# A change to a kernel

A Trainium2 kernel in raw Bass. Each change is traced through the code before it is run; then its result is given, and at the end why.

## The inputs

The reference program's inputs, by name, type and shape:

~~~text
x: float32 [2, 512, 128]
ctx_1024: float32 [2, 77, 128]
mask_BxS2_ik0: int32 [2, 77]
L0_xattn_Wq: float32 [128, 128]
L0_xattn_Wk: float32 [128, 128]
L0_xattn_Wv: float32 [128, 128]
L0_xattn_Wo: float32 [128, 128]
L0_ffn_ln1_w: float32 [128]
L0_ffn_ln1_b: float32 [128]
L0_ffn_q_w: float32 [128, 128]
L0_ffn_q_b: float32 [128]
L0_ffn_k_w: float32 [128, 128]
L0_ffn_k_b: float32 [128]
L0_ffn_v_w: float32 [128, 128]
L0_ffn_v_b: float32 [128]
L0_ffn_o_w: float32 [128, 128]
L0_ffn_o_b: float32 [128]
L0_ffn_ln2_w: float32 [128]
L0_ffn_ln2_b: float32 [128]
L0_ffn_router_w: float32 [128, 16]
L0_ffn_fc1_w: float32 [16, 128, 512]
L0_ffn_fc1_b: float32 [16, 512]
L0_ffn_fc2_w: float32 [16, 512, 128]
L0_ffn_fc2_b: float32 [16, 128]
L1_xattn_Wq: float32 [128, 512]
L1_xattn_Wk: float32 [128, 512]
L1_xattn_Wv: float32 [128, 512]
L1_xattn_Wo: float32 [512, 128]
L1_xattn_bo: float32 [128]
L1_ffn_Wqkv: float32 [384, 128]
L1_ffn_bqkv: float32 [384]
L1_ffn_Wo: float32 [128, 128]
L1_ffn_bo: float32 [128]
L1_ffn_g1: float32 [128]
L1_ffn_be1: float32 [128]
L1_ffn_g2: float32 [128]
L1_ffn_be2: float32 [128]
L1_ffn_Wg: float32 [8, 128]
L1_ffn_W1: float32 [8, 128, 512]
L1_ffn_b1: float32 [8, 512]
L1_ffn_W2: float32 [8, 512, 128]
L1_ffn_b2: float32 [8, 128]
L2_xattn_Wq: float32 [1024, 128]
L2_xattn_Wk: float32 [1024, 128]
L2_xattn_Wv: float32 [1024, 128]
L2_xattn_Wu: float32 [128, 1024]
L2_xattn_bu: float32 [128]
L2_xattn_qn_w: float32 [64]
L2_xattn_qn_b: float32 [64]
L2_xattn_kn_w: float32 [64]
L2_xattn_kn_b: float32 [64]
L2_ffn_norm1_w: float32 [128]
L2_ffn_norm2_w: float32 [128]
L2_ffn_wq: float32 [128, 128]
L2_ffn_wk: float32 [128, 128]
L2_ffn_wv: float32 [128, 128]
L2_ffn_wo: float32 [128, 128]
L2_ffn_router_w: float32 [128, 8]
L2_ffn_sh_gate: float32 [128, 256]
L2_ffn_sh_up: float32 [128, 256]
L2_ffn_sh_down: float32 [256, 128]
L2_ffn_e_gate: float32 [8, 128, 256]
L2_ffn_e_up: float32 [8, 128, 256]
L2_ffn_e_down: float32 [8, 256, 128]
L3_xattn_Wq: float32 [1024, 128]
L3_xattn_Wk: float32 [1024, 128]
L3_xattn_Wv: float32 [1024, 128]
L3_xattn_Wo: float32 [128, 1024]
L3_xattn_bo: float32 [128]
L3_ffn_gate_v: float32 [8, 128]
L3_ffn_gate_g: float32 [8]
L3_ffn_gate_b: float32 [8]
L3_ffn_w1_v: float32 [8, 512, 128]
L3_ffn_w1_g: float32 [8, 512]
L3_ffn_b1: float32 [8, 512]
L3_ffn_w2_v: float32 [8, 128, 512]
L3_ffn_w2_g: float32 [8, 128]
L3_ffn_b2: float32 [8, 128]
~~~

## The kernel

This version passes the check below. Parts that the changes do not touch are left out, as marked.

~~~python
from contextlib import ExitStack
import numpy as np
import concourse.bass as bass
from concourse import mybir
ALU = mybir.AluOpType
ACT = mybir.ActivationFunctionType
F32 = mybir.dt.float32
BF16 = mybir.dt.bfloat16
I32 = mybir.dt.int32
AX_X = mybir.AxisListType.X
P = 128
B = 2
S = 512
TB = S // P
NT = B * TB
KV = 77
BANK = 512
# ... lines 18 to 25 left out
    dict(G=1, H=16, dh=8, mask=True, qk_norm=False, bias=False),
    dict(G=4, H=8, dh=64, mask=False, qk_norm=False, bias=True),
    dict(G=8, H=16, dh=64, mask=False, qk_norm=True, bias=True),
    dict(G=8, H=16, dh=64, mask=False, qk_norm=False, bias=True),
]
MOE = [
    dict(E=16, C=4, act=ACT.Gelu, W=1028),
    dict(E=8, C=4, act=ACT.Relu, W=1028),
    dict(E=8, C=2, act=ACT.Silu, W=768),
    dict(E=8, C=4, act=ACT.Silu, W=1028),
]
CAPACITY = 2 * -(-B * S // 16)
E0 = 16
SLOTS = E0 * CAPACITY
TILES1 = B * S // P + 8 - 1
ROWS_OUT = B * S + TILES1 * P
# ... lines 42 to 124 left out
def expert_layout(inp):
    up = lambda w: w
    down = lambda w: w.reshape(w.shape[0], -1, P, P).transpose(0, 2, 1, 3).reshape(w.shape[0], P, -1)
    bias = lambda v: v.reshape(v.shape[0], 4, P).transpose(0, 2, 1)
# ... lines 129 to 143 left out
def program(nc, x, mask, packed, experts, rows, zeros, out, answers, sorted_out, tokens_in, parts_q, parts_k, at):
    ctx = ExitStack()
    with ctx:
        def sb(name, shape, dt=F32):
            return ctx.enter_context(nc.sbuf_tensor(name, shape, dt))
# ... lines 149 to 162 left out
        wexp = sb("wexp", [P, 2, 1028])
# ... lines 164 to 168 left out
        small = sb("small", [P, 4, 64])
# ... lines 170 to 173 left out
        tile_e = sb("tile_e", [P, 24], I32)
# ... lines 175 to 181 left out
        def bank(n, lo, hi, rows=P):
            return psum[0:rows, n * BANK + lo:n * BANK + hi]
        def take(sizes):
            views, a = {}, 0
            for name, n in sizes.items():
                views[name] = arena[:, a:a + n]
                a += n
            assert a <= ARENA, a
            return views
        def two(v):
            return v.rearrange("p (j n) -> p j n", j=2)
        X = take(dict(qT=8192, E=4 * CHUNKED, PT=3 * CHUNKED, sq=2048, xn=NT * P))
        X2 = take(dict(qT=8192, qn=4096, qsq=4096, kn=2048, gap=768, E=4 * CHUNKED, PT=3 * CHUNKED))
# ... lines 195 to 206 left out
        U = take(dict(P=16 * S, q=8 * S, k=8 * S, v0=TB * HS * 32, top=32, mp=48, rest=16, xn=S, lg=NT * 16, gap=32,
# ... lines 208 to 217 left out
        spare = wexp[:, :, :].rearrange("p s n -> p (s n)")
# ... lines 219 to 222 left out
        H = take(dict(qkv=NT * 384, prod=4 * S, sc=128, cc=NT * P))
        M = take(dict(h=2 * 2048, s=2048, w2n=1024, s2=8 * P, diag=8 * P, gv=P, gwT=8, ga=P, gb=P, gc=P,
                      m12=256, pre=256, tot=16, mk=256, gT=NT * P, gates=NT * 16))
        logits, xn_moe = U["lg"], values_out_all[:, 1280:1280 + NT * P]
# ... lines 227 to 229 left out
        s1_all, s2_col = n_sum[:, 0:32], n_sum[:, 32:40]
        hT, sg, w2n = two(M["h"]), two(M["s"]), two(M["w2n"])
        D = take(dict(past_M=12032, w=2 * 1028, xin=4 * P, xe=2 * P, h=2 * 512, y=4 * P, back=16 * P, loc=256, slot=64))
        ranks, row_sums = D["xin"][:, 0:P], D["xin"][:, 2 * P:2 * P + 64]
# ... lines 234 to 239 stand in the diff
        in_held = [sem(f"in_held{n}") for n in range(5)]
        dve_step, pool_step = sems("dve_step pool_step")
        x_stat, x_rstd, x_xn, x_xTp, x_xT = sems("x_stat x_rstd x_xn x_xTp x_xT")
        kn_ps, kn_ok, kT_ps, k_ps, v_ps, k_own, v_own = sems("kn_ps kn_ok kT_ps k_ps v_ps k_own v_own")
# ... lines 244 to 259 left out
        m_stat, m_rstd, m_xn, m_xTp, m_xT, lg_ps, lg_ok = sems("m_stat m_rstd m_xn m_xTp m_xT lg_ps lg_ok")
# ... lines 261 to 266 left out
        w0_in = [sem(f"w0_in{n}") for n in range(4)]
        d_stored = [sem(f"d_stored{n}") for n in range(4)]
        d_back = [sem(f"d_back{n}") for n in range(4)]
        slots_ok, d_hot = sems("slots_ok d_hot")
        d_T, d_xe, d_H, d_h, d_O, d_y, d_done = sems("d_T d_xe d_H d_h d_O d_y d_done")
        f_stat, f_rstd, f_done = sems("f_stat f_rstd f_done")
        cleared, tiles_ok, sent = sems("cleared tiles_ok sent")
        q_in = [sem(f"q_in{n}") for n in range(4)]
        t1_e, t1_p, t1_av = sems("t1_e t1_p t1_av")
        block = ctx.enter_context(nc.Block())
        def tile(i, j):
            return bass.ds(i * P + j * S, P)
# ... lines 279 to 286 left out
            def then(self, instruction):
                self.n += 1
                instruction.then_inc(self.sem, 1)
                at = self.base + self.n
                self.eng.wait_ge(self.sem, at if self.i is None else self.i * self.per + at)
        AFTER0, HELD0, STORED0, BACK0 = E0, 2 + E0, 16 * (1 + E0 // 4), 16 * 4
# ... lines 293 to 331 left out
        def block_done(eng, n):
            if n == 0:
                eng.wait_ge(in_x, 16)
            elif n % 2:
# ... lines 336 to 472 left out
        def _(sp):
            sp.dma_start(x_res[:, :].rearrange("p (t d) -> p t d", d=P),
                         x.rearrange("(t p) d -> p t d", p=P)).then_inc(in_x, 16)
            first = 0
            for n, end in enumerate(ends):
                sp.dma_start(held[:, first:end], packed[:, first:end]).then_inc(in_held[n], 16)
                first = end
                if n == 0:
                    sp.dma_start(mask_i[:, :, :], mask).then_inc(in_mask, 16)
            def load(l, e, side):
                W = MOE[l]["W"]
                src = experts[l].rearrange("e p n -> p e n")[:, bass.ds(e, 1), :]
                sp.dma_start(wexp[:, side:side + 1, 0:W], src).then_inc(w_in[side], 16)
            def load0(e, side):
                src = experts[0].rearrange("e p n -> p e n")[:, bass.ds(e, 1), :]
                sp.dma_start(W0[side].unsqueeze(1), src).then_inc(w0_in[side], 16)
            def store_answer(e, side):
                sp.wait_ge(d_y, e + 3)
                dst = answers.rearrange("(e p) d -> p e d", p=P)[:, bass.ds(e, 1), :]
                sp.dma_start(dst, D["y"][:, side * P:(side + 1) * P].unsqueeze(1)).then_inc(d_stored[side], 16)
            def load_ahead(e, side):
                sp.wait_ge(d_O, e + 1)
                load0(e + 4, side)
            def store_split(u, b):
                q_rows = parts_q[u, b].rearrange("(p n) t -> p n t", n=3)
                first = 2 * (B * u + b) + 1
                for n, (k_ready, k_at, q_ready, q_at) in enumerate(((hi_ok, first, hi_ok, first + 1),
                                                                    (k_split, first, q_split, first),
                                                                    (k_split, first + 1, q_split, first + 1))):
                    sp.wait_ge(k_ready, k_at)
                    sp.dma_start(parts_k[u, b, n].rearrange("(p n) t -> p n t", n=3),
                                 k_parts[:, n, :].unsqueeze(1).broadcast_to([P, 3, S])).then_inc(part_out[b], 16)
                    sp.wait_ge(q_ready, q_at)
                    sp.dma_start(q_rows[:, n, :], q_parts[:, n, :]).then_inc(part_out[b], 16)
            def load_group(u, x):
                b, g = divmod(x, 4)
                if x >= 4:
                    sp.wait_ge(ut_ps, t_count(u, "keys", 8 * (x - 4) + 7, 1))
                for n in range(3):
                    rows = slice(24 * n, 24 * n + 24)
                    sp.dma_start(k_ring[rows, x % 4, :, :],
                                 parts_k[u, b, n].rearrange("(h e) t -> e h t", e=24)[:, 4 * g:4 * g + 4, :])\
                      .then_inc(rep_in[x % 4], 16)
                    sp.dma_start(q_ring[rows, x % 4, :, :],
                                 parts_q[u, b].rearrange("(h e) t -> e h t", e=24)[:, 4 * g:4 * g + 4, :])\
                      .then_inc(rep_in[x % 4], 16)
            def load_top(u, x):
                sp.wait_ge(ut_ok, t_count(u, "top", x))
                for j in range(4):
                    sp.dma_start(q_ring[ROWS:ROWS + 3, x % 4, j, :], top_row[3 * j:3 * j + 3, x % 2, :]).then_inc(top_in[x % 2], 16)
            def selfattn(u):
                store_split(u, 0)
                sp.wait_ge(ones_set, u + 1)
                split_stored(sp, u, 0)
                for x in range(4):
                    load_group(u, x)
                for x in range(GROUPS):
                    load_top(u, x)
                    if x == 1:
                        store_split(u, 1)
                        split_stored(sp, u, 1)
# ... lines 534 to 542 left out
            sp.wait_ge(uo_ps, 4 * 2 * GROUPS)
            for side in range(2, 4):
                load0(side, side)
            for e in range(8):
                sp.dma_start(rows3[:, e, :], rows[e]).then_inc(n_in, 16)
            sp.dma_start(tokens_in[B * S:ROWS_OUT, :], zeros).then_inc(cleared, 16)
            with sp.Fori(0, E0 // 4 - 1) as i:
                for k in range(4):
                    load_ahead(i * 4 + k, k)
                    store_answer(i * 4 + k, k)
# ... lines 553 to 575 stand in the diff
                n = MOE[l]["E"] + (l == 2)
                sp.wait_ge(ye_ps, 2 + KB[l])
                if l == 2:
                    selfattn(1)
# ... lines 580 to 582 left out
                with sp.Fori(0, (n - 2) // 2) as i:
                    for side in range(2):
                        sp.wait_ge(ye_ps, i * 4 + (2 + KB[l] + 2 * side + 2))
                        load(l, i * 2 + (side + 2), side)
                if n % 2:
                    sp.wait_ge(ye_ps, 2 + KB[l] + 2 * (n - 2))
                    load(l, n - 1, 0)
            block_done(sp, 8)
            sp.dma_start(out.rearrange("(t p) d -> p t d", p=P),
                         x_res[:, :].rearrange("p (t d) -> p t d", d=P)).then_inc(stored, 16)
            sp.wait_ge(stored, 16)
        @block.gpsimd
        def _(pool):
# ... lines 596 to 599 left out
            def rsqrt(dst, src, ready, at, done):
                pool.wait_ge(ready, at)
                n = src.shape[-1]
                pool.tensor_tensor(dst, src, half[0:src.shape[0], 0:n], ALU.pow).then_inc(done, 1)
# ... lines 604 to 634 left out
            def inverse_norms():
                pool.wait_ge(n_max, 1)
                for v in (s1_all[:, 0:16], s1_all[:, 16:32], s2_col):
                    pool.tensor_tensor(v, v, half[:, 0:v.shape[-1]], ALU.pow).then_inc(n_inv, 1)
            def xattn(l):
                L = XATTN[l]
                all_tokens(x_stat, l + 1, x_rstd)
                if L["bias"]:
# ... lines 643 to 652 left out
                for n in range(HALVES[l]):
# ... lines 654 to 664 left out
                    inv = small[:, n % 4, 16:24].unsqueeze(2).broadcast_to([P, 8, KV])
# ... lines 666 to 690 left out
            def queues():
                pool.wait_ge(slots_ok, 1)
                for side in range(4):
                    pool.wait_ge(d_stored[side], 16 * (1 + E0 // 4))
                for g, n in returns():
                    pool.indirect_dma_start(
                        D["back"][:, n * P:(n + 1) * P], None, answers,
                        bass.IndirectOffsetOnAxis(ap=slot_i[:, n:n + 1], axis=0))\
# ... lines 699 to 721 stand in the diff
                gv = small[0:8, 0, 33:34]
                step.then(pool.tensor_tensor(gv, gv, half[0:8, 0:1], ALU.pow))
                pool.tensor_tensor(gv, gv, w("m3_gate_g"), ALU.mult).then_inc(n_pow, 1)
            def row_norms3():
# ... lines 726 to 729 left out
            def experts3():
                pool.wait_ge(n_s2, 2)
                with pool.Fori(0, 4) as i:
                    for side in range(2):
                        pool.wait_ge(w_in[side], i * 16 + 16 * (WB[3][side] + 1))
                        carry(5 + side)
                        pool.tensor_copy(s1_now[:, side, :], s1_all[:, bass.ds(i * 8 + side * 4, 4)])
                        pool.tensor_tensor(w2n[:, side, :].rearrange("p (c d) -> p c d", d=P),
                                           wexp[:, side, 512:1024].rearrange("p (c d) -> p c d", d=P),
                                           M["s2"][:, bass.ds(i * 256 + side * P, P)].unsqueeze(1).broadcast_to([P, 4, P]),
                                           ALU.mult).then_inc(w2n_ok, 1)
            for l in range(4):
# ... lines 742 to 744 left out
                elif l != 3:
# ... lines 746 to 750 left out
                elif l == 1:
# ... lines 752 to 756 left out
                elif l == 3:
# ... lines 758 to 761 left out
        def _(act):
# ... lines 763 to 946 left out
            def gating(l):
                E_ = MOE[l]["E"]
# ... lines 949 to 961 left out
            def turned_gates(l):
                E_ = MOE[l]["E"]
                act.wait_ge(gT_ps, [1, 2, 0, 3][l])
                act.activation(gatesT[0:E_, :], psum[0:E_, GB[l] * BANK:(GB[l] + 2) * BANK], ACT.Copy).then_inc(gT_ok, 1)
            def experts(l):
                m = MOE[l]
                n, func = m["E"], m["act"]
                def hidden(e, side, b):
# ... lines 970 to 975 left out
                    for c in range(4):
# ... lines 977 to 979 left out
                        kw = dict(bias=wexp[:, side, 1024 + c:1025 + c])
# ... lines 981 to 999 left out
                if l == 2:
                    for b in range(B):
                        hidden(n, 0, b)
# ... lines 1003 to 1017 stand in the diff
                block_done(act, 7)
                act.activation(M["gv"][0:8, :], w("m3_gate_v"), ACT.Square, accum_out=small[0:8, 0, 32:33]).then_inc(n_gv, 1)
                act.wait_ge(n_gvT, 1)
                act.activation(M["gwT"], bank(7, 0, 8), ACT.Copy).then_inc(n_gv, 1)
# ... lines 1022 to 1025 left out
            def experts0():
                def activate(e, side, i):
                    act.wait_ge(d_H, e + 1)
                    act.wait_ge(w0_in[side], i * 16 + 16)
                    for c in range(4):
                        last = act.activation(D["h"][:, side % 2 * BANK + c * P:side % 2 * BANK + (c + 1) * P],
                                              bank(2 + side % 2, c * P, (c + 1) * P), ACT.Gelu,
                                              bias=W0[side][:, 1024 + c:1025 + c])
                    last.then_inc(d_h, 1)
                act.preload_act_table(ACT.Gelu)
                def gates_turned(e, side, i):
                    if isinstance(e, int) and e == E0 - 3:
# ... lines 1038 to 1043 left out
            for l in range(4):
# ... lines 1045 to 1047 left out
                elif l == 3:
# ... lines 1049 to 1056 left out
                elif l == 1:
                    experts1()
                else:
                    experts(l)
        @block.vector
        def _(dve):
# ... lines 1063 to 1065 left out
            dve.sem_inc(d_xe, 2)
            dve.sem_inc(x_done, 2)
            dve.sem_inc(d_y, 2)
# ... lines 1069 to 1075 left out
            def carry(j):
                dve.memset(small[:, j, 63:64], 0.0)
# ... lines 1078 to 1113 left out
            def centre_weights():
                held_in(dve, 3)
                for v in (by_head(w("x2_wq")), by_head(w("x2_wk"))):
                    step.then(dve.tensor_reduce(small[:, 1, 0:16], v, AX_X, ALU.add))
                    step.then(dve.tensor_scalar(small[:, 1, 16:32], small[:, 1, 0:16], 1.0 / 64, None, ALU.mult))
                    step.then(dve.tensor_tensor(v, v, small[:, 1, 16:32].unsqueeze(2).broadcast_to([P, 16, 64]),
                                                ALU.subtract))
                dve.memset(small[:, 1, 63:64], 0.0).then_inc(centred, 1)
# ... lines 1122 to 1173 left out
            def xattn(l):
# ... lines 1175 to 1198 left out
                if L["qk_norm"]:
# ... lines 1200 to 1202 left out
                    dve.wait_ge(x_xTp, 2 * l + 2)
# ... lines 1204 to 1292 left out
            def selfattn(u):
# ... lines 1294 to 1302 left out
                def normalise(x):
# ... lines 1304 to 1306 left out
                    inv = small[:, 2 + x % 2, 0:16].rearrange("p (t j) -> p t j", t=TB).unsqueeze(3)
# ... lines 1308 to 1311 left out
                def projected(b):
                    r_, x_ = (v[:, b * S:(b + 1) * S] for v in (r_res, x_res))
                    dve.wait_ge(us_ps, s_count(u, "project", b))
                    dve.tensor_tensor(r_, r_, bank(s_bank("project", b), 0, BANK), ALU.add).then_inc(us_ok, 1)
                    dve.wait_ge(us_ok, s_count(u, "project", b))
                    if u == 0:
                        step.then(dve.tensor_tensor(tiles(r_), tiles(r_), wide(w("s0_o_b")), ALU.add))
                    dve.tensor_tensor(x_, x_, r_, ALU.add)
# ... lines 1320 to 1323 left out
                def routed(b):
                    E_ = MOE[l]["E"]
                    dve.wait_ge(us_ps, s_count(u, "router", b))
                    dve.tensor_copy(logits[:, b * TB * E_:(b + 1) * TB * E_], bank(s_bank("router", b), 0, TB * E_))\
# ... lines 1328 to 1353 left out
            def experts_input(l, src):
# ... lines 1355 to 1363 left out
                E_ = MOE[l]["E"]
                dve.wait_ge(lg_ps, l // 2 + 1)
                src = bank(XT[l] + 2, 0, NT * E_)
                if l == 3:
                    dve.tensor_tensor(logits[:, 0:NT * E_].rearrange("p (t e) -> p t e", e=E_),
# ... lines 1369 to 1375 stand in the diff
                norms3()
                experts_input(l, x_res)
            def two_token():
                held_in(dve, 2)
                sc = H["sc"]
                heads = lambda v: v.rearrange("p (n d) -> p n d", d=32)
                qkv = H["qkv"].rearrange("p (b t n) -> p b t n", b=B, t=TB)
                prod = H["prod"].rearrange("p (q k n) -> p q k n", q=B, k=B)
# ... lines 1384 to 1389 stand in the diff
                    last = dve.tensor_tensor(qkv[:, b], raw, w("h_bqkv").unsqueeze(1).broadcast_to([P, TB, 384]), ALU.add)
                step.then(last)
                for j in range(B):
                    for k in range(B):
# ... lines 1394 to 1412 left out
                for b in range(B):
                    r_ = r_res[:, b * S:(b + 1) * S]
                    dve.wait_ge(t_y, b + 1)
                    step.then(dve.tensor_tensor(r_, r_, bank(2 + b, 0, BANK), ALU.add))
                    step.then(dve.tensor_tensor(tiles(r_), tiles(r_), wide(w("h_bo")), ALU.add))
                moments(r_res, m_stat)
                experts_input(1, r_res)
            def norms3():
                dve.wait_ge(n_gv, 1)
                dve.tensor_scalar(small[0:8, 0, 33:34], small[0:8, 0, 32:33], 1e-24, None, ALU.max).then_inc(n_max, 1)
                dve.wait_ge(n_pow, 1)
                dve.tensor_scalar(M["gv"][0:8, :], w("m3_gate_v"), small[0:8, 0, 33:34], None, ALU.mult).then_inc(n_pow, 1)
            def norm_rows3():
                dve.wait_ge(n_ok, 1)
                for n in range(2):
                    for e in range(4 * n, 4 * n + 4):
                        last = dve.tensor_scalar(M["diag"][:, e * P:(e + 1) * P], w("ident"), s2_col[:, e:e + 1], None, ALU.mult)
                    last.then_inc(n_diag, 1)
            def top_mask(dst, src, n, shape):
                bc = lambda v: v.unsqueeze(2).broadcast_to(shape)
                best = small[:, 0, 0:NT] if n == 0 else small[:, 0, 8:16]
                first = small[:, 0, 16:24]
                step.then(dve.tensor_reduce(best, src, AX_X, ALU.max))
                step.then(dve.tensor_tensor(dst, src, bc(best), ALU.is_equal))
                step.then(dve.tensor_tensor(dst, dst, w("firstness", 0, shape[2]).unsqueeze(1).broadcast_to(shape), ALU.mult))
                step.then(dve.tensor_reduce(first, dst, AX_X, ALU.max))
                step.then(dve.tensor_tensor(dst, dst, bc(first), ALU.is_equal))
            def gating(l):
                E_ = MOE[l]["E"]
                shape = [P, NT, E_]
                n = NT * E_
                bc = lambda v: v.unsqueeze(2).broadcast_to(shape)
                t3 = lambda v: v[:, 0:n].rearrange("p (t e) -> p t e", e=E_)
                LG, ga, gb, gc = t3(logits), t3(M["ga"]), t3(M["gb"]), t3(M["gc"])
                G_ = gates[:, :, 0:E_]
                total = small[:, 0, 24:32]
                if l == 3:
                    dve.wait_ge(lg_ok, 2)
                    top_mask(ga, LG, 0, shape)
                    step.then(dve.scalar_tensor_tensor(M["gc"][:, 0:n], M["ga"][:, 0:n], FMIN, logits[:, 0:n], ALU.mult, ALU.add))
                    top_mask(gb, gc, 1, shape)
                    dve.tensor_tensor(G_, ga, gb, ALU.add).then_inc(gate_ok, 1)
                else:
                    m1, m2 = (M["m12"][:, k * n:k * n + n] for k in range(2))
                    top_mask(t3(m1), LG, 0, shape)
                    step.then(dve.scalar_tensor_tensor(M["gc"][:, 0:n], m1, FMIN, logits[:, 0:n], ALU.mult, ALU.add))
                    top_mask(t3(m2), gc, 1, shape)
                    dve.tensor_tensor(gc, LG, bc(small[:, 0, 0:NT]), ALU.subtract).then_inc(g_sub, 1)
# ... lines 1461 to 1464 left out
                if l == 0:
# ... lines 1466 to 1473 left out
                    step.then(dve.tensor_tensor(D["loc"], bank(0, 0, 2 * n), M["mk"], ALU.mult))
                    step.then(dve.tensor_tensor(ranks, D["loc"][:, 0:n], D["loc"][:, n:2 * n], ALU.add))
                    return
                if l == 2:
                    step.then(dve.tensor_reduce(small[:, 0, 0:NT], gc, AX_X, ALU.max))
                    dve.tensor_tensor(gc, gc, bc(small[:, 0, 0:NT]), ALU.subtract).then_inc(g_sub, 1)
# ... lines 1480 to 1486 left out
                if l != 2:
                    add_biases(l)
            def places_in_tiles(n):
                at, first = Z["at"][:, 0:n], Z["first"][:, 0:n]
                slot = small[:, 0, 48:48 + n]
# ... lines 1492 to 1505 left out
            def places1():
                n, E_ = NT * 8, 8
                shape = [P, NT, E_]
                t3 = lambda v: v[:, 0:n].rearrange("p (t e) -> p t e", e=E_)
                e8 = lambda v: v.rearrange("p (e k) -> p e k", k=8)
                square = [P, 8, 8]
                m, pre, ga = t3(M["m12"]), t3(M["pre"]), t3(M["ga"])
# ... lines 1513 to 1519 stand in the diff
                dve.tensor_tensor(M["tot"][:, 0:E_], pre[:, NT - 1, :], m[:, NT - 1, :], ALU.add).then_inc(g_m, 1)
                dve.tensor_copy(gates[:, :, 0:E_], m).then_inc(gate_ok, 1)
                dve.wait_ge(g_loc, 2)
# ... lines 1523 to 1528 left out
                step.then(dve.tensor_tensor(ga, t3(bank(0, 0, n)), start.unsqueeze(1).broadcast_to(shape), ALU.add))
                step.then(dve.tensor_tensor(ga, ga, m, ALU.mult))
                step.then(dve.tensor_reduce(small[:, 0, 48:56], ga, AX_X, ALU.add))
# ... lines 1532 to 1538 left out
                dve.tensor_tensor(row_i[:, 0:24], row, off, ALU.add).then_inc(slots_ok, 1)
                step.then(dve.tensor_tensor(e8(M["mk"][:, 128:192]), e8(w("r_within")), each, ALU.mult))
                step.then(dve.tensor_reduce(ended, e8(M["mk"][:, 128:192]), AX_X, ALU.add))
                past = M["h"][:, 2048:2240].rearrange("p (j e) -> p j e", e=8)
# ... lines 1543 to 1574 stand in the diff
                dve.wait_ge(gate_ok, [1, 2, 0, 3][l])
                dve.tensor_tensor(acc[:, :], acc[:, :], psum[:, BB[l] * BANK:(BB[l] + 2) * BANK], ALU.add).then_inc(b2_ok, 1)
                dve.wait_ge(b2_ok, [1, 2, 0, 3][l])
            def gates0():
                E_ = E0
                n = NT * E_
                shape = [P, NT, E_]
                bc = lambda v: v.unsqueeze(2).broadcast_to(shape)
                ga = M["ga"][:, 0:n].rearrange("p (t e) -> p t e", e=E_)
                G_ = gates[:, :, 0:E_]
                total = small[:, 0, 24:32]
                q3 = lambda v: v.rearrange("p (n e) -> p n e", e=E_)
                place = D["slot"][:, 0:16]
                step.then(dve.tensor_tensor(q3(M["pre"]), q3(M["mk"]),
                                            w("queue").unsqueeze(1).broadcast_to([P, 2 * NT, E_]), ALU.mult))
                step.then(dve.tensor_tensor(M["pre"], M["pre"], D["loc"], ALU.add))
                step.then(dve.tensor_reduce(place, q3(M["pre"]), AX_X, ALU.add))
                dve.tensor_copy(slot_i[:, 0:16], place).then_inc(slots_ok, 1)
# ... lines 1593 to 1603 left out
                step.then(dve.tensor_reduce(D["slot"][:, 48:64], q3(M["mk"]), AX_X, ALU.add))
            def experts(l):
# ... lines 1606 to 1617 left out
                def gather(e, side, b):
                    dve.wait_ge(ye_ps, e * 2 + (2 + KB[l] + b + 1))
                    dve.wait_ge(acc_ok, e * 2 + (2 + KB[l] + b - 1))
                    for t in range(TB):
                        a = acc[:, b * S + t * P:b * S + t * P + P]
                        last = dve.scalar_tensor_tensor(a, bank(4 + b, t * P, t * P + P),
                                                        gflat[:, bass.ds(e + (b * TB + t) * 16, 1)], a, ALU.mult, ALU.add)
# ... lines 1625 to 1630 left out
            def experts0():
                def features(e, side, i):
                    dve.wait_ge(d_T, e + 1)
                    dve.tensor_scalar(D["xe"][:, side % 2 * P:(side % 2 + 1) * P], bank(side % 2, 0, P),
                                      w("s0_ln2_w"), w("s0_ln2_b"), ALU.mult, ALU.add).then_inc(d_xe, 1)
                def answer(e, side, i):
                    dve.wait_ge(d_O, e + 1)
                    dve.wait_ge(d_stored[side], i * 16 + 16)
                    dve.tensor_copy(D["y"][:, side * P:(side + 1) * P], bank(4 + side % 2, 0, P)).then_inc(d_y, 1)
                def selected(e, side, i):
                    if not isinstance(e, int) or e > 1:
                        dve.wait_ge(d_T, e - 1)
                    dve.tensor_tensor(chosen[side % 2].rearrange("p (t c) -> p t c", c=P),
                                      w("places").unsqueeze(1).broadcast_to([P, NT, P]),
                                      ranks.rearrange("p (t e) -> p t e", e=E0)[:, :, bass.ds(e, 1)].broadcast_to([P, NT, P]),
# ... lines 1646 to 1650 left out
                add_biases(0)
# ... lines 1652 to 1660 left out
                for g in range(2 * B):
                    dve.wait_ge(d_back[g], 16 * 4)
                    for n in [n for group, n in returns() if group == g]:
                        a = x_res[:, n % NT * P:(n % NT + 1) * P]
                        last = dve.scalar_tensor_tensor(a, D["back"][:, n * P:(n + 1) * P], D["slot"][:, 48 + n:49 + n], a,
# ... lines 1666 to 1699 left out
        def _(pe):
            pe.sem_inc(ye_ps, 2)
            ident = w("ident")
            mm, turn = pe.matmul, pe.transpose
            def prep(l):
# ... lines 1705 to 1709 left out
                if l == 1:
                    pe.wait_ge(d_h, 2 + E0)
                    pe.wait_ge(d_y, 2 + E0)
                elif l == 2:
                    pe.wait_ge(d_y, HELD0 + TILES1)
# ... lines 1715 to 1759 left out
                for b, half in parts:
# ... lines 1761 to 1765 left out
                    mm(psum[:, first + HALF:first + CHUNKED], wo[:, 0:P], w("nought"), start=True, stop=True).then_inc(w_ps, 1)
# ... lines 1767 to 1775 left out
            def xattn(l):
# ... lines 1777 to 1788 left out
                for b in range(B):
# ... lines 1790 to 1792 left out
                    last.then_inc(x_xTp, 1)
# ... lines 1794 to 1896 left out
            def selfattn(u):
# ... lines 1898 to 1981 left out
                def router(b):
                    E_ = MOE[l]["E"]
# ... lines 1984 to 2031 left out
            def project(first, src, weights):
                for t in range(NT):
                    last = mm(bank(first + t // TB, t % TB * P, (t % TB + 1) * P), src[:, t * P:(t + 1) * P], weights,
# ... lines 2035 to 2037 left out
            def experts_input(l, src):
# ... lines 2039 to 2041 left out
                E_ = MOE[l]["E"]
                router_w = M["gwT"] if l == 3 else w(f"m{l}_router")
                for t in range(NT):
                    pe.wait_ge(m_xT, (l - 1) + t // TB + 1)
                    last = mm(bank(XT[l] + 2, t * E_, (t + 1) * E_), xT_all[:, t * P:(t + 1) * P], router_w,
# ... lines 2047 to 2051 left out
            def two_token():
# ... lines 2053 to 2057 left out
                for t in range(NT):
                    mm(bank(t, 0, 384), xT_all[:, t * P:(t + 1) * P], w("h_wqkv"), start=True, stop=True).then_inc(qkv_ps, 1)
# ... lines 2060 to 2065 left out
            def norms3():
                held_in(pe, 4)
                pe.wait_ge(n_pow, 2)
                turn(bank(7, 0, 8), M["gv"][0:8, :], ident[0:8, 0:8]).then_inc(n_gvT, 1)
                pe.wait_ge(n_gv, 2)
            def norm_rows3():
                for n in range(2):
                    pe.wait_ge(n_diag, n + 1)
                    mm(bank(4 + n, 0, BANK), w("ones"), M["diag"][:, n * BANK:(n + 1) * BANK],
                       start=True, stop=True).then_inc(n_row, 1)
            def gating(l):
                E_ = MOE[l]["E"]
                if l == 0:
                    pe.wait_ge(g_m, 1)
                    mm(bank(0, 0, 256), w("before"), M["m12"], start=True, stop=True)
                    mm(bank(0, 0, 256), w("ones"), M["pre"], start=False, stop=True, skip_group_check=True)
                    mm(bank(0, P, 256), w("ones"), M["tot"].unsqueeze(1).broadcast_to([P, NT, E_]),
                       start=False, stop=True, skip_group_check=True).then_inc(g_loc, 1)
                elif l != 2:
                    turned_gates(l)
                    biases(l)
            def places1():
                n = NT * 8
                pe.wait_ge(g_m, 2)
                mm(bank(0, n, n + 8), w("ones"), M["tot"][:, 0:8], start=True, stop=True)
                mm(bank(0, 0, n), w("before"), M["m12"][:, 0:n], start=True, stop=True)
                mm(bank(0, 0, n), w("ones"), M["pre"][:, 0:n], start=False, stop=True, skip_group_check=True).then_inc(g_loc, 1)
            def rows_of_tiles(n):
                pe.wait_ge(g_m, 3)
                for i in range(n):
                    last = mm(bank(1, 0, 48), lane_of[:, i, :], place_of[:, i].rearrange("p k j -> p (k j)"),
                              start=(i == 0), stop=(i == n - 1))
                last.then_inc(g_loc, 1)
            def experts1():
                def turned(j):
# ... lines 2101 to 2135 stand in the diff
            def turned_gates(l):
                E_ = MOE[l]["E"]
                n = [1, 2, 0, 3][l]
                pe.wait_ge(gate_ok, n)
                for t in range(NT):
                    last = turn(psum[0:E_, GB[l] * BANK + t * P:GB[l] * BANK + (t + 1) * P], gates[:, t, 0:E_], ident)
                last.then_inc(gT_ps, 1)
            def biases(l):
                E_ = MOE[l]["E"]
                n = [1, 2, 0, 3][l]
                pe.wait_ge(gT_ok, n)
                for t in range(NT):
                    last = mm(psum[:, BB[l] * BANK + t * P:BB[l] * BANK + (t + 1) * P], gatesT[0:E_, t * P:(t + 1) * P],
# ... lines 2149 to 2152 left out
            def experts(l):
                m = MOE[l]
                C = m["C"]
                def hidden(e, side, b):
                    if b == 0:
                        pe.wait_ge(w_in[side], load_count(l, e, side))
                    for c in range(4):
                        if l != 2:
                            pe.wait_ge(h_ok, e * 8 + (HB[l] + 4 * b + c + 1))
                        elif c < 2:
# ... lines 2163 to 2165 left out
                        mm(bank(c, 0, BANK), wexp[:, side, c * P:(c + 1) * P], xT_all[:, b * S:(b + 1) * S],
                           start=True, stop=True).then_inc(h_ps, 1)
                def output(e, side, b):
# ... lines 2169 to 2175 left out
                    for t in range(TB):
                        for c in range(C):
                            down = w2n[:, side, c * P:(c + 1) * P] if l == 3 else wexp[:, side, BANK + c * P:BANK + (c + 1) * P]
                            last = mm(bank(4 + b, t * P, (t + 1) * P), hT[:, b, c * BANK + t * P:c * BANK + (t + 1) * P], down,
# ... lines 2180 to 2184 left out
                else:
                    pe.wait_ge(m_xT, l + 1)
                    pe.wait_ge(lg_ok, l // 2 + 1)
                expert_order(pe, l, hidden, output, lambda late: gating(l) if late else None)
            def experts0():
                def queue(e, side, i):
                    pe.wait_ge(d_hot, e + 1)
                    pe.wait_ge(d_xe, e + 1)
                    for t in range(NT):
                        last = mm(bank(side % 2, 0, P), xn_moe[:, t * P:(t + 1) * P], chosen[side % 2][:, t * P:(t + 1) * P],
                                  start=(t == 0), stop=(t == NT - 1))
                    last.then_inc(d_T, 1)
                def hidden(e, side, i):
                    pe.wait_ge(w0_in[side], i * 16 + 16)
                    pe.wait_ge(d_xe, e + 3)
                    pe.wait_ge(d_h, e + 1)
                    for c in range(4):
                        last = mm(bank(2 + side % 2, c * P, (c + 1) * P), W0[side][:, c * P:(c + 1) * P],
                                  D["xe"][:, side % 2 * P:(side % 2 + 1) * P], start=True, stop=True)
                    last.then_inc(d_H, 1)
                def output(e, side, i):
                    pe.wait_ge(d_h, e + 3)
                    pe.wait_ge(d_y, e + 1)
                    for c in range(4):
                        last = mm(bank(4 + side % 2, 0, P), D["h"][:, side % 2 * BANK + c * P:side % 2 * BANK + (c + 1) * P],
                                  W0[side][:, BANK + c * P:BANK + (c + 1) * P], start=(c == 0), stop=(c == 3))
                    last.then_inc(d_O, 1)
                def gates_turned(e, side, i):
                    if isinstance(e, int) and e == E0 - 3:
# ... lines 2214 to 2217 left out
            for l in range(4):
# ... lines 2219 to 2221 left out
                elif l == 3:
# ... lines 2223 to 2234 left out
def kernel(**inputs):
# ... lines 2236 to 2239 left out
    at, first = {}, 0
    for name, block in blocks.items():
        at[name] = (first, block.shape[0], block.shape[1])
# ... lines 2243 to 2258 left out
    tokens_in = nc.dram_tensor("tokens_in", (ROWS_OUT, P), F32, kind="Internal").ap()
# ... lines 2260 to 2265 left out
~~~

## The check

Each version is built for the chip and then run in the instruction-level simulator with its race detector on. The run must end, and the outputs must be finite and agree with the reference within bounds. A version can fail by a data race, a semaphore race, a deadlock, NaN or inf, wrong values, a read of memory that it has not written, or a refusal by the build. The simulator fills memory that was never written with NaN and refuses most reads of bytes that still belong to an earlier tile.

## Change 1, to the kernel above

~~~diff
--- before.py
+++ after.py
@@ -234,6 +234,8 @@
         chosen = [D["back"][:, n * 1024:(n + 1) * 1024] for n in range(2)]
         W0 = [wexp[:, 0, :], wexp[:, 1, :], D["w"][:, 0:1028], D["w"][:, 1028:2056]]
         Z = take(dict(lane=1024, which=2 * 24 * 8, off=24, row=24, at=16, first=16))
+        R = take(dict(past_M=12032, xin=8 * P, xe=2 * P, h=2 * 512, y=4 * P, gap=608, w=8 * 1028))
+        back1 = M["s"][:, 0:NT * P]
         lane_of = Z["lane"].bitcast(BF16).rearrange("p (n c) -> p n c", c=P)
         place_of = Z["which"].bitcast(BF16).rearrange("p (n k j) -> p n k j", k=2, j=24)
         in_x, in_mask, stored, const_ok = sems("in_x in_mask stored const_ok")
@@ -553,23 +555,16 @@
             for k in range(4):
                 store_answer(E0 - 4 + k, k)
             def queues1():
-                def weights(j):
-                    e = sp.value_load(tile_e[0:1, j:j + 1], min_val=0, max_val=7)
-                    src = experts[1].rearrange("e p n -> p e n")[:, bass.ds(e, 1), :]
-                    sp.dma_start(W0[j % 4].unsqueeze(1), src).then_inc(w0_in[j % 4], 16)
+                sp.wait_ge(x_xTp, 2 * B)
+                for e in range(8):
+                    sp.dma_start(R["w"][:, e * 1028:(e + 1) * 1028], experts[1][e]).then_inc(w0_in[e % 4], 16)
                 sp.wait_ge(m_xn, 2 + B)
                 sp.dma_start(tokens_in[0:B * S, :].rearrange("(t p) d -> p t d", p=P),
                              r_res[:, :].rearrange("p (t d) -> p t d", d=P)).then_inc(sent, 16)
-                sp.wait_ge(tiles_ok, 1)
-                for j in range(4):
-                    weights(j)
-                for j in range(TILES1 - 4):
-                    sp.wait_ge(d_O, AFTER0 + j + 1)
-                    weights(j + 4)
                 for side in range(4):
                     sp.wait_ge(d_back[side], BACK0 + 16 * len(range(side, TILES1, 4)))
                 for b in range(B):
-                    sp.dma_start(D["back"][:, b * S:(b + 1) * S].rearrange("p (t d) -> p t d", d=P),
+                    sp.dma_start(back1[:, b * S:(b + 1) * S].rearrange("p (t d) -> p t d", d=P),
                                  sorted_out[b * S:(b + 1) * S, :].rearrange("(t p) d -> p t d", p=P)).then_inc(d_stored[b], 16)
             queues1()
             for l in range(2, 4):
@@ -699,23 +694,25 @@
                         .then_inc(d_back[g], 16)
             def queues1():
                 def fetch(j):
-                    if j >= 4:
-                        pool.wait_ge(d_T, AFTER0 + j - 3)
-                    pool.indirect_dma_start(D["xin"][:, j % 4 * P:(j % 4 + 1) * P], None, tokens_in,
+                    if j >= 8:
+                        pool.wait_ge(d_T, AFTER0 + j - 7)
+                    elif j >= 4:
+                        pool.wait_ge(q_in[j % 4], 16)
+                    pool.indirect_dma_start(R["xin"][:, j % 8 * P:(j % 8 + 1) * P], None, tokens_in,
                                             bass.IndirectOffsetOnAxis(ap=row_i[:, j:j + 1], axis=0)).then_inc(q_in[j % 4], 16)
                 def deliver(j):
                     pool.wait_ge(d_y, HELD0 + j + 1)
                     pool.indirect_dma_start(sorted_out, bass.IndirectOffsetOnAxis(ap=row_i[:, j:j + 1], axis=0),
-                                            D["y"][:, j % 4 * P:(j % 4 + 1) * P], None).then_inc(d_back[j % 4], 16)
+                                            R["y"][:, j % 4 * P:(j % 4 + 1) * P], None).then_inc(d_back[j % 4], 16)
                 pool.wait_ge(cleared, 16)
                 pool.wait_ge(sent, 16)
                 pool.wait_ge(slots_ok, 2)
-                for j in range(4):
+                for j in range(8):
                     fetch(j)
                 for j in range(TILES1):
                     deliver(j)
-                    if j + 4 < TILES1:
-                        fetch(j + 4)
+                    if j + 8 < TILES1:
+                        fetch(j + 8)
             def router_norm3():
                 held_in(pool, 4)
                 pool.wait_ge(n_max, 2)
@@ -1003,15 +1000,18 @@
                 act.preload_act_table(ACT.Exp)
             def experts1():
                 turned_gates(1)
+                for side in range(4):
+                    act.wait_ge(w0_in[side], 16 * (E0 // 4 + 2))
+                act.wait_ge(tiles_ok, 1)
                 for j in range(TILES1):
-                    act.wait_ge(w0_in[j % 4], 16 * (E0 // 4 + j // 4 + 1))
+                    at = act.value_load(tile_e[0:1, j:j + 1], min_val=0, max_val=7 * 1028)
                     if j >= 2:
                         act.wait_ge(d_O, AFTER0 + j - 1)
                     act.wait_ge(d_H, AFTER0 + j + 1)
                     for c in range(4):
-                        last = act.activation(D["h"][:, j % 2 * BANK + c * P:j % 2 * BANK + (c + 1) * P],
+                        last = act.activation(R["h"][:, j % 2 * BANK + c * P:j % 2 * BANK + (c + 1) * P],
                                               bank(2 + j % 2, c * P, (c + 1) * P), ACT.Relu,
-                                              bias=W0[j % 4][:, 1024 + c:1025 + c])
+                                              bias=R["w"][:, bass.ds(at + (1024 + c), 1)])
                     last.then_inc(d_h, 1)
             def norms3():
                 held_in(act, 4)
@@ -1369,7 +1369,7 @@
                                       src.rearrange("p (t e) -> p t e", e=E_),
                                       w("m3_gate_b").unsqueeze(1).broadcast_to([P, NT, E_]), ALU.add).then_inc(lg_ok, 1)
                 else:
-                    dve.tensor_copy(logits[:, 0:NT * E_], src).then_inc(lg_ok, 1)
+                    dve.tensor_copy(M["gb"][:, 0:NT * E_], src).then_inc(lg_ok, 1)
             def moe_input(l):
                 held_in(dve, 4)
                 moments(x_res, m_stat)
@@ -1384,6 +1384,7 @@
                 moments(x_res, a_stat)
                 dve.wait_ge(a_rstd, SELF_AT[1] + 1)
                 scaled(r_res, x_res, done=h0_ok)
+                centre_weights()
                 for b in range(B):
                     dve.wait_ge(qkv_ps, (b + 1) * TB)
                     raw = psum[:, b * TB * BANK:(b + 1) * TB * BANK].rearrange("p (t n) -> p t n", n=BANK)[:, :, 0:384]
@@ -1513,7 +1514,7 @@
                 tiles_of, start = small[:, 0, 32:40], small[:, 0, 40:48]
                 ended = small[:, 1, 32:40]
                 dve.wait_ge(lg_ok, 1)
-                top_mask(m, t3(logits), 0, shape)
+                top_mask(m, t3(M["gb"]), 0, shape)
                 step.then(dve.memset(pre[:, 0, :], 0.0))
                 for t in range(1, NT):
                     step.then(dve.tensor_tensor(pre[:, t, :], pre[:, t - 1, :], m[:, t - 1, :], ALU.add))
@@ -1543,32 +1544,37 @@
                 step.then(dve.tensor_tensor(past, ended.unsqueeze(1).broadcast_to([P, 24, 8]),
                                             w("r_tile").unsqueeze(2).broadcast_to([P, 24, 8]), ALU.is_le))
                 step.then(dve.tensor_reduce(small[:, 2, 0:24], past, AX_X, ALU.add))
-                dve.tensor_scalar(tile_e[:, 0:24], small[:, 2, 0:24], 7.0, None, ALU.min).then_inc(tiles_ok, 1)
+                dve.tensor_scalar(tile_e[:, 0:24], small[:, 2, 0:24], 7.0, 1028.0, ALU.min, ALU.mult).then_inc(tiles_ok, 1)
             def experts1():
                 def features(j):
-                    dve.wait_ge(d_T, AFTER0 + j + 1)
+                    at = dve.value_load(tile_e[0:1, j:j + 1], min_val=0, max_val=7 * 1028)
                     if j >= 2:
                         dve.wait_ge(d_H, AFTER0 + j - 1)
-                    dve.tensor_copy(D["xe"][:, j % 2 * P:(j % 2 + 1) * P], bank(j % 2, 0, P)).then_inc(d_xe, 1)
+                    dve.tensor_copy(wexp[:, j % 2, 0:BANK], R["w"][:, bass.ds(at, BANK)])
+                    dve.wait_ge(d_T, AFTER0 + j + 1)
+                    dve.tensor_copy(R["xe"][:, j % 2 * P:(j % 2 + 1) * P], bank(j % 2, 0, P)).then_inc(d_xe, 1)
                 def answer(j):
                     dve.wait_ge(d_O, AFTER0 + j + 1)
                     if j >= 4:
                         dve.wait_ge(d_back[j % 4], BACK0 + 16 * (j // 4))
-                    dve.tensor_copy(D["y"][:, j % 4 * P:(j % 4 + 1) * P], bank(4 + j % 2, 0, P)).then_inc(d_y, 1)
+                    dve.tensor_copy(R["y"][:, j % 4 * P:(j % 4 + 1) * P], bank(4 + j % 2, 0, P)).then_inc(d_y, 1)
                 places1()
-                centre_weights()
-                dve.wait_ge(sent, 16)
-                add_biases(1)
+                dve.wait_ge(tiles_ok, 1)
+                for side in range(4):
+                    dve.wait_ge(w0_in[side], 16 * (E0 // 4 + 2))
                 features(0)
                 features(1)
                 for j in range(TILES1):
                     if j + 2 < TILES1:
                         features(j + 2)
                     answer(j)
+                    if j == 3:
+                        dve.wait_ge(sent, 16)
+                        add_biases(1)
                 for b in range(B):
                     r_ = r_res[:, b * S:(b + 1) * S]
                     dve.wait_ge(d_stored[b], STORED0 + 16)
-                    step.then(dve.tensor_tensor(r_, r_, D["back"][:, b * S:(b + 1) * S], ALU.add))
+                    step.then(dve.tensor_tensor(r_, r_, back1[:, b * S:(b + 1) * S], ALU.add))
             def add_biases(l):
                 acc = r_res if l == 1 else x_res
                 dve.wait_ge(b2_ps, [1, 2, 0, 3][l])
@@ -2101,35 +2107,42 @@
                     pe.wait_ge(q_in[j % 4], 16 * (j // 4 + 1))
                     if j >= 2:
                         pe.wait_ge(d_xe, HELD0 + j - 1)
-                    turn(bank(j % 2, 0, P), D["xin"][:, j % 4 * P:(j % 4 + 1) * P], ident).then_inc(d_T, 1)
+                    turn(bank(j % 2, 0, P), R["xin"][:, j % 8 * P:(j % 8 + 1) * P], ident).then_inc(d_T, 1)
                 def hidden(j):
-                    pe.wait_ge(w0_in[j % 4], 16 * (E0 // 4 + j // 4 + 1))
                     pe.wait_ge(d_xe, HELD0 + j + 1)
                     if j >= 2:
                         pe.wait_ge(d_h, HELD0 + j - 1)
                     for c in range(4):
-                        last = mm(bank(2 + j % 2, c * P, (c + 1) * P), W0[j % 4][:, c * P:(c + 1) * P],
-                                  D["xe"][:, j % 2 * P:(j % 2 + 1) * P], start=True, stop=True)
+                        last = mm(bank(2 + j % 2, c * P, (c + 1) * P), wexp[:, j % 2, c * P:(c + 1) * P],
+                                  R["xe"][:, j % 2 * P:(j % 2 + 1) * P], start=True, stop=True)
                     last.then_inc(d_H, 1)
                 def output(j):
                     pe.wait_ge(d_h, HELD0 + j + 1)
                     if j >= 2:
                         pe.wait_ge(d_y, HELD0 + j - 1)
                     for c in range(4):
-                        last = mm(bank(4 + j % 2, 0, P), D["h"][:, j % 2 * BANK + c * P:j % 2 * BANK + (c + 1) * P],
-                                  W0[j % 4][:, BANK + c * P:BANK + (c + 1) * P], start=(c == 0), stop=(c == 3))
+                        last = mm(bank(4 + j % 2, 0, P), R["h"][:, j % 2 * BANK + c * P:j % 2 * BANK + (c + 1) * P],
+                                  R["w"][:, bass.ds(first_of[j] + (BANK + c * P), P)], start=(c == 0), stop=(c == 3))
                     last.then_inc(d_O, 1)
+                def place_read(j):
+                    first_of[j] = pe.value_load(tile_e[0:1, j:j + 1], min_val=0, max_val=7 * 1028)
+                first_of = {}
                 places1()
                 turned_gates(1)
                 rows_of_tiles(NT)
                 biases(1)
-                pe.wait_ge(slots_ok, 2)
+                for side in range(4):
+                    pe.wait_ge(w0_in[side], 16 * (E0 // 4 + 2))
+                pe.wait_ge(tiles_ok, 1)
+                place_read(0)
+                place_read(1)
                 turned(0)
                 turned(1)
                 hidden(0)
                 for j in range(TILES1):
                     if j + 2 < TILES1:
                         turned(j + 2)
+                        place_read(j + 2)
                     if j + 1 < TILES1:
                         hidden(j + 1)
                     output(j)
~~~

### Trace

1. Hunks in order.
 - Layout: new `R` (xin 8\*P, xe, h, y, gap 608, w 8\*1028) and `back1` in `M["s"]`.
 - SP `queues1`: all 8 experts are loaded into `R["w"]` on `w0_in[e % 4]` behind `x_xTp`. The per-tile loads and the `tiles_ok`/`d_O` waits go, and the results return to `back1`.
 - Pool `queues1`: token ring 4 to 8 slots, still four semaphores `q_in[j % 4]`; fetches run 8 ahead.
 - ACT `experts1`: full `w0_in` waits, `tiles_ok`, `value_load`, dynamic bias column, `R["h"]`.
 - DVE: router logits go to `M["gb"]`; `centre_weights()` moves into `two_token`; `top_mask` reads `M["gb"]`; `tile_e` is multiplied by 1028; `features` copies 512 weight columns into `wexp[:, j % 2]`; `add_biases(1)` moves after tile 3; sums read `back1`.
 - PE `experts1`: `R["xin"]` slot j % 8, weights from `wexp` and `R["w"]`, `place_read`, full `w0_in` waits.

2. Space. R is 12032 + 1024 + 256 + 1024 + 512 + 608 = 15456, then 8224 more gives 23680 columns. `ARENA` and `CHUNKED` are in lines left out. X2 already holds 19200 + 7\*CHUNKED, so X2 exceeds 23680 once CHUNKED is above 640. The total cannot be formed further.

3. Does the early load of `R["w"]` overwrite live bytes of `xattn(1)`? The wait `x_xTp >= 4` means both transposes of layer 1 have completed. `R["w"]` starts at 15456. In X, E and PT end at 8192 + 7\*CHUNKED, below 15456 if CHUNKED is at most 1037, and `xn` behind them is consumed by the transposes. The constant 608 fits such a layout, but CHUNKED is not printed, so nothing is proved here against the change.

4. `w0_in` counts. Layer 0 gives each side 16 \* E0/4 = 64. Eight loads add 32 per side: 96. Every new wait asks 16 \* (4 + 2) = 96, the full total. Two loads in flight on one semaphore do no harm where only the sum is awaited.

5. Expert offsets. `tile_e` holds min(count, 7) \* 1028, at most 7196, integral and far below 2^24. The bias column is at + 1024 + c, at most 7196 + 1027 = 8223, inside 8224. The down weights end at 7196 + 1024. DVE, ACT and PE each wait on `tiles_ok` before their loads. The ranges agree.

6. `wexp` copy. `features(j)` waits `d_H >= AFTER0 + j - 1` for j >= 2, so `hidden(j - 2)` has finished reading slot j % 2. The copy precedes the `xe` copy on DVE, a strict FIFO engine, whose increment `d_xe` reaches HELD0 + j + 1, and `hidden(j)` waits for it. Trip 0 fills slot 0, trip 7 slot 1 after hidden(5), trip 14 slot 0 after hidden(12). It closes.

7. `back1` and `M["gb"]`. M's h spans 0:4096, so `back1` is 4096:5120. Z, with its 1024 + 384 + 80 columns, and `past` at 2048:2240 both lie in h. SP writes `back1` only after all `d_back`. `M["gb"]` is written by the router copy and read by `top_mask` after `lg_ok >= 1`. The names match.

8. `d_back`. deliver(4) waits `d_y >= HELD0 + 5`, and answer(4) itself waited `d_back[0] >= BACK0 + 16`. deliver(0) has therefore landed before deliver(4) increments the same semaphore. This ring still has four slots and four semaphores and is sound.

9. `q_in`, first trips. fetch(0..3) issue freely and each semaphore heads for 16. fetch(4) first does `pool.wait_ge(q_in[0], 16)`, so fetch(0) has landed; likewise fetch(5..7). After them `q_in[0]` heads for 32 by fetch(4), with no wait on Pool for that value. Slot bytes are separate: fetch(4) uses slot 4.

10. `q_in`, trip 8. Pool runs deliver(0), then fetch(8). fetch(8) waits `d_T >= AFTER0 + 1`, meaning turned(0) is done. That protects slot 0's bytes. Does anything prove that fetch(4), the preceding user of `q_in[0]`, has landed? turned(4) waits `q_in[0] >= 16 * (4 // 4 + 1) = 32`, so d_T at AFTER0 + 5 would prove it, but only AFTER0 + 1 is asked.

11. The indirect path: deliver(0) waits `d_y >= HELD0 + 1`, so answer(0) has run, hence output(0). On PE the order is turned(0), turned(1), hidden(0), turned(2), hidden(1), output(0). The furthest turn implied is turned(2), which needs `q_in[2] >= 16`. turned(4) comes only in trip j = 2, after output(1). DVE has reached features(2), which again needs turned(2). Nothing reaches fetch(4).

12. So fetch(4) and fetch(8) may both be in flight on `q_in[0]`, while PE's turned(4) waits for the intermediate value 32. Some engine completions of fetch(8) can stand in for missing ones of fetch(4). The Trainium skill's DMA page states that two DMAs in flight sharing one semaphore let such a wait pass before the earlier one has fully landed, and that being on the same queue does not order them. Issue order on Pool therefore does not close it.

13. Middle and last trips. fetch(11) on `q_in[3]` follows deliver(3), which implies turned(5); fetch(7) is proved by turned(7), which waits 32. fetch(14) on `q_in[2]` follows deliver(6), implying turned(8); fetch(10) is proved by turned(10), which waits 48. The gap is two tiles on each trip from 8 to 14. In the old code fetch(j) waited on turned(j - 4), exactly the preceding user of that semaphore.

14. Deadlock check. fetch(8) needs turned(0) and deliver(0), which need tiles 0 to 2 only, already fetched. `add_biases(1)` after answer(3) needs `biases(1)`, which PE issues before its tile loop and which needs `gT_ok` from ACT's `turned_gates(1)`, issued before its tile loop. `gate_ok` comes from `places1`. No cycle is visible. The bank used by `biases(1)` (`BB[1]`) is not printed.

15. Weighing. The offsets, `wexp`, `w0_in` and the return ring close. Unprinted values leave the arena overlap open. The definite fault is `q_in`: after widening to 8 slots on four semaphores, two unordered DMAs can meet one intermediate wait, on trips 8 to 14. It is independent of the data values and should be reported as a semaphore race. The associated read of `R["xin"]` slot 4 before fetch(4) is complete is its consequence.

Verdict before the run: it fails with a semaphore race (chance of passing: 12 in 100).

### Result

The version failed with a semaphore race.

~~~text
SemaphoreRace: PE (I-8280) waits for semaphore $247 q_in0 >= 32, which can be met by Pool (I-751) (incremented it to 32) and also by Pool (I-771) (incremented it to 48): on hardware the wait may pass after either.
~~~

## Trying a fix

Steps 10 to 13 found this: PE I-8280 is the wait in turned(4) for q_in0 >= 32, Pool I-751 is fetch(4), reaching 32, and I-771 is fetch(8), reaching 48. Every fetch from 4 on must first await its predecessor's full count; more semaphores could exceed the kernel's budget.

~~~diff
--- before.py
+++ after.py
@@ -697,6 +697,6 @@
                     if j >= 8:
                         pool.wait_ge(d_T, AFTER0 + j - 7)
-                    elif j >= 4:
-                        pool.wait_ge(q_in[j % 4], 16)
+                    if j >= 4:
+                        pool.wait_ge(q_in[j % 4], 16 * (j // 4))
                     pool.indirect_dma_start(R["xin"][:, j % 8 * P:(j % 8 + 1) * P], None, tokens_in,
                                             bass.IndirectOffsetOnAxis(ap=row_i[:, j:j + 1], axis=0)).then_inc(q_in[j % 4], 16)
~~~

fetch(j) now follows both turned(j - 8), which frees its slot, and the landing of fetch(j - 4), so each increment is ordered after those that PE's wait counts. fetch(8) asks 32 and fetch(12) asks 48, all from fetches already issued, so no deadlock arises and no semaphore is added. The remaining risk is a second fault in unprinted lines, such as an arena overlap of the early expert loads or of the logits. Chance of passing: 83 in 100.

The patched version passed the check.

The run confirms that ordering each new increment behind the previous landing on its semaphore is enough for the check; the patched version was not run on a chip. The patch cures the fault and keeps the eight-slot ring. It gives up part of the fetch overlap: at most four token fetches are in flight, and Pool's later deliveries queue behind its landing waits. The return ring needs no such change. The words "must first await" above are stricter than the rule: a wait of fetch(j) on turned(j - 4), which itself comes after PE's wait for the previous count, would also be a safe order.

## Why change 1 failed

The rule that decides the case is the one that step 12 takes from the Trainium skill's DMA page: the engines of a DMA add their increments separately, so an intermediate count proves a landing only where each later DMA on that semaphore is ordered after that landing or after the wait for the count.

Before the change, `pool.wait_ge(d_T, AFTER0 + j - 3)` gave that order, since turned(j - 4) had itself waited for the previous user. On a chip, turned(4) could read stale partitions of `R["xin"]` slot 4 (not run).

The trace in hindsight. The forecast was right. Step 10 decided it, and steps 11 and 12 closed the indirect path. In step 13, deliver(3) implies turned(5) and deliver(6) implies turned(8), as counted. Step 3, step 2's total and the bank in step 14 rested on left-out lines; the patched version keeps those layouts and the early `R["w"]` loads, so the check accepts them, which settles nothing about the chip.

To carry over. When a DMA ring gets more slots than it has completion semaphores and an intermediate count is awaited, check separately that each new DMA follows either the landing of the previous DMA on its semaphore or the wait that counts that landing; a wait that frees the slot's bytes no longer proves it.
